# A change to a kernel

A Trainium2 kernel in raw Bass. Each change is traced through the code before it is run; then its result is given, and at the end why.

## The inputs

From the reference program:

~~~python
kernel_name = 'mk_vit_tower_d1_tok_img768_r4_1faef9'
~~~

The reference program's inputs, by name, type and shape:

~~~text
x: float32 [64, 12, 224, 224]
L0_tok_channel_weights: float32 [12, 192]
L0_attn_Wq: float32 [192, 192]
L0_attn_bq: float32 [192]
L0_attn_Wk: float32 [192, 192]
L0_attn_bk: float32 [192]
L0_attn_Wv: float32 [192, 192]
L0_attn_bv: float32 [192]
L0_ffn_w_router: float32 [4, 192]
L0_ffn_gamma1: float32 [192]
L0_ffn_beta1: float32 [192]
L0_ffn_w1: float32 [1344, 192]
L0_ffn_b1: float32 [1344]
L0_ffn_w2: float32 [384, 960]
L0_ffn_b2: float32 [384]
~~~

## The kernel

This version passes the check below. Parts that the changes do not touch are left out, as marked.

~~~python
from contextlib import ExitStack
import numpy as np
import concourse.bass as bass
from concourse import mybir
ALU = mybir.AluOpType
ACT = mybir.ActivationFunctionType
AX = mybir.AxisListType
F32 = mybir.dt.float32
F16 = mybir.dt.float16
C, SIDE, PATCH = 12, 224, 16
GRID = SIDE // PATCH
T = GRID * GRID
HT = T // 2
D = 192
DC = D // 2
E = 4
CAP = T // 2
H, DH = 12, 16
HID = 4 * D
F1 = HID + 3 * D
NF = HID // 128
Z = 2 * C + 1
ZS = Z + 1
U = E * ZS
GRP = 8
QUAD = 4
PAIR = 2
TILES = 3
PLANES = PAIR * C // TILES
# ... lines 30 to 41 stand in the diff
_at = 0
for _name, _w in (("ident", 128), ("plane", TILES * PAIR * C), ("den", 128), ("mask8", 128), ("one13", 128),
                  ("mask4", 4 * 32 + 4 * 5), ("col8", GRP), ("col4", QUAD), ("rep25", 128), ("rep13", 128),
                  ("rep12", 24), ("mask2", 24), ("emask", 2 * E), ("last", U), ("rowsel", GRID), ("half", 16)):
    CONST[_name] = (_at, _w)
    _at += _w
NCONST = _at
def constants():
    c = np.zeros((128, NCONST), np.float32)
    def put(name, a):
        a = np.asarray(a, np.float32)
        at, w = CONST[name]
        c[: a.shape[0], at:at + w] = a.reshape(a.shape[0], w)
    p, q = np.arange(128)[:, None], np.arange(128)[None, :]
    put("ident", p == q)
    plane = np.zeros((PP, TILES, PAIR * C))
    for t in range(TILES):
        for r in range(PP):
            plane[r, t, t * PLANES + r // GRID] = 1
    put("plane", plane)
    put("den", (p // 32 == q // 32) & (p % 32 == DH))
    put("mask8", p // 16 == q // 16)
    put("one13", (p == q) & (p % 16 == 13))
    j = np.arange(148)[None, :]
    put("mask4", np.where(j < 128, p // 32 == j // 32, p // 32 == (j - 128) // 5))
    put("col8", p // 16 == np.arange(GRP)[None, :])
    put("col4", p // 32 == np.arange(QUAD)[None, :])
    put("rep25", (q % 32 == p)[:Z])
    put("rep13", (q % 16 == p)[:13])
    k = np.arange(24)
    put("rep12", (k[None, :] % 12 == np.arange(12)[:, None]))
    put("mask2", k[None, :] // 12 == k[:, None] // 12)
    d = np.arange(DC)[:, None, None] + DC * np.arange(2)[None, :, None]
    put("emask", d < (D >> (E - 1 - np.arange(E)))[None, None, :])
    put("last", (np.arange(U) % ZS == Z)[None, :])
    put("rowsel", p[:PP] % GRID == np.arange(GRID)[None, :])
    put("half", np.full((128, 16), -0.5))
    return c
PIECES = GRID // 2
# ... lines 81 to 86 stand in the diff
    for m in range(GRP // PAIR):
        for t in range(TILES):
            for p in range(PIECES):
                slot = n // EARLY - GRP if n < EARLY * GRP else n - EARLY * GRP
                ops.append((slot, ("pool", m, t, p)))
                n += 1
            ops.append((slot + (1 if slot < 0 else 0.5), ("own_row", m, t)))
            if TILES * m + t + NX < TILES * GRP // PAIR:
                ops.append((slot + (1 if slot < 0 else 0.5), ("fetch", m, t)))
        later = 1 if slot < 0 else 2
        ops.append((slot + later, ("planes", m)))
        ops.append((slot + later + 1, ("tok", m)))
    at = slot + 4
    ops += [(at, ("norm1_scale",)), (at + 2, ("norm1",)), (at + 3, ("norm1_turn",)), (at + 4, ("norm1_key",)),
            (at + 5, ("own_image", 0, 0))]
    at += 6
    for i in range(GRP):
        if i + 1 < GRP:
            ops.append((at + 1.3 * i, ("own_image", i + 1, 0)))
        ops.append((at + 1.3 * i, ("first_max", i)))
    at += 1.3 * GRP
    ops += [(at, ("shift1",)), (at + 1, ("shift1_turn",)), (at + 2, ("shift1_key",)), (at + 3, ("own_image", 0, 1))]
    at += 4
    for i in range(GRP):
        if i + 1 < GRP:
            ops.append((at + i, ("own_image", i + 1, 1)))
        ops.append((at + i, ("first_exp", i)))
        ops.append((at + i + 1.5, ("first_mix", i)))
    for q in range(GRP // QUAD):
        for k, name in enumerate(("stream_sum", "stream", "stream_turn", "stream_norm")):
            ops.append((at + 2 + 4 * q + QUAD - 0.2 + k, (name, q)))
    at += 14
    ops += [(at, ("gate_scale",)), (at + 1, ("gate_logits",)), (at + 3, ("gates",)), (at + 4, ("gate_rows",))]
    for r in range(ROUNDS):
        ops.append((at + 5 + 0.5 * r, ("choose", r)))
    at += 5 + 0.5 * ROUNDS
    ops += [(at + 0.5, ("chosen",)), (at + 1, ("spread",))]
    return sorted(ops, key=lambda o: o[0])
def turn(dg):
    ops = [("turn_u", dg, 0), ("turn_u", dg, 1), ("project", dg, 0)]
    return ops + [("turn_u", dg, i) for i in range(2, GRP)] + [("project", dg, 1)]
def body(with_next):
    ops = []
    slots = {s: [] for s in range(-GRP, H * GRP)}
    if with_next:
        for slot, op in front():
            slots[min(int(np.floor(slot)), H * GRP - 1)].append((op[0], 1) + op[1:])
        ops.append(("load", 1))
    ops.append(("gate8", 0))
    for i in range(GRP):
        ops.append(("hidden", 0, i))
        if i == 0:
            ops.append(("values", 0, 0))
        heads = range(3 * (i - 2), 3 * (i - 2) + 3) if 2 <= i < 6 else ()
        for h in heads:
            ops.append(("peak", 0, 0, h))
        ops += slots[i - GRP]
        if i == 4:
            ops.append(("shift", 0, 0, 0))
        if i == 6:
            ops.append(("shift", 0, 0, 1))
        if i < NRES:
            ops.append(("residual", 0, i))
    for i in range(GRP):
# ... lines 151 to 163 stand in the diff
        if i + 2 < GRP:
            fill[1] = [("project", 0, i + 2)] + fill[1]
        for h in range(H):
            if i + 1 < GRP:
# ... lines 168 to 176 stand in the diff
    ops += rest[2:5]
    for k in range(FC2):
        ops.append(("fc2", 0, GRP - 1, k))
    ops += rest[5:]
    return ops
def ring_of(op):
    name, key = op[0], op[1:]
    if name == "first_mix":
        g, i = key
        k = [("uT", (g, i // QUAD))]
        return (k if i % QUAD == 0 else []), []
    if name == "stream_sum":
        return [], [("uT", key)]
    if name == "hidden":
        ks = [("hid", key + (b,)) for b in range(NF // 2)]
        return ks, ks
    if name == "project":
# ... lines 194 to 202 stand in the diff
        return (ks if k == 0 else []), (ks if k == FC2 - 1 else [])
    if name in ONE_BANK:
        return [(name, key)], [(name, key)]
    return [], []
ONE_BANK = {"planes", "tok", "norm1_turn", "norm1_key", "first_max", "shift1_turn", "shift1_key", "first_exp",
            "stream", "stream_turn", "stream_norm", "gate_rows", "chosen", "turn_u", "residual", "values",
            "shift", "norm"}
def plan_ring(ops):
    place, count, closed_at, open_ = {}, [0] * MISC, [-MISC + s for s in range(MISC)], set()
    for n, op in enumerate(ops):
        opens, closes = ring_of(op)
        for key in opens:
            free = [s for s in range(MISC) if s not in open_]
            slot = min(free, key=lambda s: closed_at[s])
            place[key] = (slot, count[slot])
            count[slot] += 1
            open_.add(slot)
            if key in closes:
                open_.discard(slot)
                closed_at[slot] = 10 * n + 10 + opens.index(key)
        for key in closes:
            if key not in opens:
                open_.discard(place[key][0])
                closed_at[place[key][0]] = 10 * n + 10
    return place, count
LINKS = {"norm1_scale": 2, "norm1": 1, "shift1": 2, "stream": 1, "stream_norm": 2, "gate_logits": 5,
         "gates": 5, "gate_rows": 1, "choose": 2, "spread": 1, "gate8": 5}
def link_count(op):
    if op[0] == "choose" and op[2] == ROUNDS - 1:
        return 4
    return LINKS.get(op[0], 0)
def bass_vit_tower(nc, x, cw, Wq, bq, Wk, bk, Wv, bv, w_router, gamma, beta, w1, b1, w2, b2, consts, out):
    B = x.shape[0]
    NG = B // GRP
    sections = {"pro": [], "loop": body(True), "last": body(False)}
    sections["pro"] = [("load", 0)] + [(op[0], 0) + op[1:] for _, op in front()] + turn(0)
# ... lines 239 to 241 left out
    with ctx:
        def sb(name, shape, dt=F32):
            return ctx.enter_context(nc.sbuf_tensor(name, shape, dt))
        def sem(name):
            return ctx.enter_context(nc.semaphore(name))
# ... lines 247 to 267 left out
        urec = sb("urec", [HT, 2, QUAD])
        z_tok = sb("z_tok", [HT, 2, GRP, 32])
        zT = sb("zT", [128, GRP // QUAD, T])
# ... lines 271 to 283 left out
        qs = sb("qs", [KS + 1, NSTACK, H, T], F16)
        ks = sb("ks", [KS + 1, NSTACK, H, T], F16)
        vals = sb("vals", [HT, 2, 2, H, 32])
        peaks = sb("peaks", [HT, 2, 2, 6])
        shiftT = sb("shiftT", [6, 2, T], F16)
        Pb = sb("Pb", [HT, NP, 2, T])
# ... lines 290 to 292 left out
        oT = sb("oT", [128, 3, T])
# ... lines 294 to 298 left out
        G4 = sb("G4", [128, QUAD, D])
# ... lines 300 to 302 left out
        banks = [ctx.enter_context(nc.psum_tensor(f"bank{b}", [128, 512], F32)) for b in range(8)]
        score_ps = banks[0:2]
        peak_ps = banks[2:4]
        misc_ps = banks[4:8]
# ... lines 307 to 323 left out
        Gc = scratch(Z, D)
        Vp = scratch(C, D)
        w2_pad = both[0:DC, 0:2 * (HID + H * 32)] \
            .rearrange("p (o f) -> p o f", o=2)
        wa_in = Pb[0:DC, :, :, :].rearrange("p a b c -> p (a b c)")[:, 0:3 * 2 * D].rearrange("p (m o d) -> p m o d", m=3, o=2)
        wa_T = UT[0:DC, :, :].rearrange("p i t -> p (i t)")[:, 0:3 * 2 * D].rearrange("p (m o d) -> p m o d", m=3, o=2)
        early = tmp[0:C, :, :, :].rearrange("p a b c -> p (a b c)")
        cw_in = early[:, 0:D]
        cwc = early[:, D:2 * D]
        mean = sb("mean", [Z, 2])
        cwcT = sb("cwcT", [DC, 2, C])
        QKp = sb("QKp", [DC, 2, 2, 13])
        wr_in = wtok[0:E, :, :, :].rearrange("p a b c -> p (a b c)")
        RT = sb("RT", [DC, 2, E])
        GcT = sb("GcT", [DC, 2, Z])
        gb = sb("gb", [DC, 2, 2])
        GgT = sb("GgT", [DC, 2, ZS])
        L = P1[0:DC, :, :, :].rearrange("p a b c -> p (a b c)")[:, 0:2 * U].rearrange("p (c e z) -> p c e z", c=2, e=E)
        b1_in = M[0:1, :]
        b2_in = rden[0:1, :, :].rearrange("p a b -> p (a b)")[:, 0:3 * D].rearrange("p (a b) -> p a b", a=3)
        A_rep = sb("A_rep", [13, 8, 16])
        S_rep = soft[0:Z, :, :].rearrange("p a b -> p (a b)")[:, 0:148]
        S12 = sb("S12", [C, 24])
        w_in = sem("w_in")
        gp_in = sem("gp_in")
        cst_in = sem("cst_in")
        zeroed = sem("zeroed")
        zeroed_dve = sem("zeroed_dve")
        turn_full, turn_free = sem("turn_full"), sem("turn_free")
        su_dve, su_pe, su_act, su_dma = sem("su_dve"), sem("su_pe"), sem("su_act"), sem("su_dma")
        bias_in = sem("bias_in")
        misc_full = [sem(f"misc_full{s}") for s in range(MISC)]
        misc_free = [sem(f"misc_free{s}") for s in range(MISC)]
        peak_full = [sem(f"peak_full{s}") for s in range(2)]
# ... lines 358 to 364 stand in the diff
        tokens_out = sem("tokens_out")
        dve_pow, gp_pow = sem("dve_pow"), sem("gp_pow")
        a_ready, aT_ready, tT_ready = sem("a_ready"), sem("aT_ready"), sem("tT_ready")
        tm_ready = sem("tm_ready")
        max1 = sem("max1")
        x_ready = sem("x_ready")
        P1_ready = sem("P1_ready")
        uT_ready = sem("uT_ready")
        z_ready, zT_ready = sem("z_ready"), sem("zT_ready")
        gates_in, gates_exp = sem("gates_in"), sem("gates_exp")
        prob_ready, sel_rows, sel_ready = sem("prob_ready"), sem("sel_rows"), sem("sel_ready")
        u_ready = sem("u_ready")
        UT_ready = sem("UT_ready")
        hid_ready = sem("hid_ready")
        resid_ready = sem("resid_ready")
        hi_ready, lo_ready = sem("hi_ready"), sem("lo_ready")
        qk_out = sem("qk_out")
        stack_in = [sem(f"stack_in{s}") for s in range(NSTACK)]
        vals_ready = sem("vals_ready")
        peaks_ready = sem("peaks_ready")
        shift_ready = sem("shift_ready")
        shift_in = [sem(f"shift_in{s}") for s in range(2)]
        oT_ready = sem("oT_ready")
        rden_ready, onT_ready = sem("rden_ready"), sem("onT_ready")
        gated, fin_ready = sem("gated"), sem("fin_ready")
        out_done = [sem(f"out_done{s}") for s in range(2)]
        link = sem("link")
        waited = sem("waited")
        block = ctx.enter_context(nc.Block())
        class At:
            def __init__(self, section, g):
                self.section, self.g = section, g
                self.place, self.per = rings[section]
# ... lines 398 to 403 left out
            def uses(self, key):
                slot, k = self.place[key]
                return slot, self.turns * self.loop_per[slot] + self.base[slot] + k
# ... lines 407 to 410 left out
                at = At(section, g)
                for op in sections[section]:
                    if op[0] in steps:
                        steps[op[0]](at, g + op[1], *op[1:])
                    at.links += link_count(op)
            walk("pro", 0)
            if NG > 1:
                with eng.Fori(0, NG - 1) as g:
                    walk("loop", g)
            walk("last", NG - 1)
        def settled(eng):
            eng.sem_inc(waited, 1)
        turns = []
        for m in range(3):
            turns.append(([(wa_in[:, m, o, DC * c:DC * c + DC], DC * (2 * c + o), DC, DC)
                           for c in range(2) for o in range(2)], wa_T[:, m, :, :].rearrange("p c e -> p (c e)")))
        turns.append(([(wr_in[:, DC * c:DC * c + DC], E * c, E, DC) for c in range(2)],
                      RT[:, :, :].rearrange("p c e -> p (c e)")))
        turns.append(([(cwc[:, DC * c:DC * c + DC], C * c, C, DC) for c in range(2)],
                      cwcT[:, :, :].rearrange("p c e -> p (c e)")))
        for c in range(2):
            for f0 in range(0, 11, 4):
                fs = range(f0, min(f0 + 4, 11))
                end = min(128 * (fs[-1] + 1), F1)
                turns.append(([(w1_in[0:min(128, F1 - 128 * f), f, DC * c:DC * c + DC], 128 * (f - f0),
                                min(128, F1 - 128 * f), DC) for f in fs], w1T[:, c, 128 * f0:end]))
        for f0 in range(0, NF + 3, 2):
            fs = range(f0, min(f0 + 2, NF + 3))
            turns.append(([(w2_pad[:, o, 128 * f:128 * f + 128], D * (f - f0) + DC * o, DC, 128)
                           for f in fs for o in range(2)],
                          w2T[:, f0:fs[-1] + 1, :].rearrange("p f o -> p (f o)")))
        turns.append(([(Gc[:, DC * c:DC * c + DC], Z * c, Z, DC) for c in range(2)],
                      GcT[:, :, :].rearrange("p c e -> p (c e)")))
# ... lines 444 to 450 stand in the diff
                sp.dma_start(wa_in[:, m, :, :], w.rearrange("(o p) d -> p o d", p=DC)).then_inc(w_in, 16)
            sp.dma_start(cw_in[:, :], cw).then_inc(w_in, 16)
            sp.dma_start(G[0:C, :], cw).then_inc(w_in, 16)
            sp.dma_start(G[2 * C:Z, :], bv.rearrange("(a d) -> a d", a=1)).then_inc(w_in, 16)
            for m, b in enumerate((bq, bk)):
                for c in range(2):
                    sp.dma_start(QKp[:, m, c, 12:13], b[DC * c:DC * c + DC].rearrange("(p a) -> p a", a=1)) \
                        .then_inc(w_in, 16)
            sp.dma_start(wr_in[:, :], w_router).then_inc(w_in, 16)
            for m, b in enumerate((gamma, beta)):
                for c in range(2):
                    sp.dma_start(gb[:, m, c:c + 1], b[DC * c:DC * c + DC].rearrange("(p a) -> p a", a=1)) \
                        .then_inc(w_in, 16)
            sp.dma_start(w1_in[:, 0:10, :], w1[0:1280, :].rearrange("(f p) d -> p f d", p=128)).then_inc(w_in, 16)
            sp.dma_start(w1_in[0:F1 - 1280, 10, :], w1[1280:F1, :]).then_inc(w_in, 16)
            sp.dma_start(w2_in[:, :, :], w2.rearrange("(o p) f -> p o f", p=DC)).then_inc(w_in, 16)
            sp.dma_start(b1_in, b1.rearrange("(a f) -> a f", a=1)).then_inc(w_in, 16)
            sp.dma_start(b2_in[:, 0:2, :], b2.rearrange("(a o f) -> a o f", a=1, o=2)).then_inc(w_in, 16)
            sp.wait_ge(su_act, 2)
            sp.dma_start(G[C:2 * C, :], Vp).then_inc(su_dma, 16)
            sp.wait_ge(turn_free, NT - 1)
            sp.wait_ge(su_dve, 4)
            sp.dma_start(w2T[DH:DH + 1, NF, :], b2_in[:, 2, :]).then_inc(bias_in, 16)
            def project(at, G_, dg, i):
                n_ = G_ * GRP + i
                sp.wait_ge(hi_ready, 2 * n_ + 2)
                sp.wait_ge(lo_ready, 2 * n_ + 2)
                sp.dma_start(qk_dram[i % 2].rearrange("m s c p t -> p (m s c) t"),
                             qk16[:, :, :, :, :].rearrange("p m s c t -> p (m s c) t")).then_inc(qk_out, 16)
                sp.wait_ge(qk_out, 16 * n_ + 16 + ONE)
                s = i % NSTACK
                for blk, (qp, kp) in enumerate(((0, 0), (0, 1), (1, 0))):
                    for m, st, part in ((0, qs, qp), (1, ks, kp)):
                        sp.dma_start(st[DH * blk:DH * blk + DH, s, :, :],
                                     qk_dram[i % 2, m, part].rearrange("c (h d) t -> d (c h) t", d=DH)) \
                            .then_inc(stack_in[s], 16)
            def shift(at, G_, dg, i, part):
                n_ = G_ * GRP + i
                sp.wait_ge(shift_ready, 2 * n_ + part + 1)
                sp.dma_start(qs[KS:KS + 1, i % NSTACK, 6 * part:6 * part + 6, :],
                             shiftT[:, part, :]).then_inc(shift_in[part], 16)
            def fc2(at, G_, dg, i, k):
                if k == FC2 - 1:
                    n_ = G_ * GRP + i
                    sp.wait_ge(fin_ready, n_ + 1 + ONE)
                    sp.dma_start(out[bass.ds(n_, 1)].rearrange("a (h p) d -> p (a h) d", p=HT),
                                 fin[:, i % 2, :, :]).then_inc(out_done[i % 2], 16)
            run(sp, {"project": project, "shift": shift, "fc2": fc2})
            for s in range(2):
                sp.wait_ge(out_done[s], 16 * B // 2 + ONE)
        @block.tensor
        def _(pe):
            pe.wait_ge(cst_in, 16)
            pe.wait_ge(w_in, 16 * W_LOADS)
            for n_, (parts, dst) in enumerate(turns):
# ... lines 506 to 525 left out
                for src, at_, r, w in parts:
                    mm = pe.transpose(misc_ps[n_ % MISC][0:w, at_:at_ + r], src, ident[0:r, 0:r])
# ... lines 528 to 551 left out
            for n3 in range(3):
                w = F1 // 3
                o = misc_ps[n3][0:U, 0:w]
# ... lines 555 to 563 left out
            def ring(at, *key):
                slot, k = at.uses(key)
                pe.wait_ge(misc_free[slot], k)
                return misc_ps[slot], misc_full[slot]
# ... lines 568 to 583 left out
            def turn_x(at, key, ready, n_):
                ps, full = ring(at, *key)
# ... lines 586 to 615 left out
            def first_mix(at, G_, dg, i):
                j = 32 * (i % QUAD)
                slot, k = at.uses(("uT", (dg, i // QUAD)))
                if i % QUAD == 0:
                    pe.wait_ge(misc_free[slot], k)
                pe.wait_ge(P1_ready, GRP * G_ + i + 1)
                for h in range(2):
                    mm = pe.matmul(misc_ps[slot][j:j + 32, 0:T], a_tok[:, h, i, :], P1[:, i % 2, h, :],
                                   start=(h == 0), stop=(h == 1))
                if i % QUAD == QUAD - 1:
                    mm.then_inc(misc_full[slot], 1)
# ... lines 627 to 632 left out
            def stream_turn(at, G_, dg, q):
                ps, full = ring(at, "stream_turn", (dg, q))
                pe.wait_ge(z_ready, 2 * G_ + q + 1)
                for h in range(2):
                    mm = pe.transpose(ps[:, HT * h:HT * h + HT], z_tok[:, h, QUAD * q:QUAD * q + QUAD, :],
# ... lines 638 to 664 left out
                    mm = pe.transpose(ps[0:U, HT * h:HT * h + HT],
                                      u_tok[:, GRP * h + i, :, :], ident[0:HT, 0:HT])
                mm.then_inc(full, 1)
            def residual(at, G_, dg, i):
                ps, full = ring(at, "residual", (dg, i))
                for h in range(2):
                    mm = pe.matmul(ps[0:HT, D * h:D * h + D], zT[:, i // QUAD, HT * h:HT * h + HT],
                                   G4[:, i % QUAD, :], start=True, stop=True)
                mm.then_inc(full, 1)
            def hidden(at, G_, dg, i):
                pe.wait_ge(UT_ready, GRP * G_ + i + 1)
                for b in range(NF // 2):
                    ps, full = ring(at, "hid", (dg, i, b))
                    for j in range(2):
                        f = 2 * b + j
                        mm = pe.matmul(ps[:, T * j:T * j + T], M[:, 128 * f:128 * f + 128], UT[:, i, :],
                                       start=True, stop=True)
                    mm.then_inc(full, 1)
            def project(at, G_, dg, i):
                pe.wait_ge(UT_ready, GRP * G_ + i + 1)
                for n_, m in enumerate("qk"):
                    ps, full = ring(at, m, (dg, i))
                    for c in range(2):
                        f = HID + D * n_ + DC * c
                        mm = pe.matmul(ps[0:DC, T * c:T * c + T], M[:, f:f + DC], UT[:, i, :],
                                       start=True, stop=True)
                    mm.then_inc(full, 1)
            def values(at, G_, dg, i):
                ps, full = ring(at, "values", (dg, i))
                for h in range(2):
                    mm = pe.matmul(ps[0:HT, D * h:D * h + D], UT[:, i, HT * h:HT * h + HT],
                                   M[:, HID + 2 * D:F1], start=True, stop=True)
                mm.then_inc(full, 1)
# ... lines 698 to 704 stand in the diff
                                   qs[0:KS, i % NSTACK, h, HT * q:HT * q + HT], ks[0:KS, i % NSTACK, h, :],
                                   start=True, stop=True)
                mm.then_inc(peak_full[s], 1)
            def shift(at, G_, dg, i, part):
                ps, full = ring(at, "shift", (dg, i, part))
                pe.wait_ge(peaks_ready, 2 * (GRP * G_ + i) + part + 1)
                for q in range(2):
                    mm = pe.transpose(ps[0:6, HT * q:HT * q + HT], peaks[:, part, q, :], ident[0:HT, 0:HT])
                mm.then_inc(full, 1)
            def score(at, G_, dg, i, h):
                s = h % 2
                if h % 6 == 0:
                    pe.wait_ge(shift_in[h // 6], 16 * (GRP * G_ + i + 1) + ONE)
                pe.wait_ge(score_free[s], 6 * (GRP * G_ + i) + h // 2 + ONE)
                for k in range(2):
                    mm = pe.matmul(score_ps[s][0:HT, T * k:T * k + T],
# ... lines 721 to 741 stand in the diff
                pe.matmul(ps[:, 0:T], const("den"), oT[:, c, :], start=True, stop=True).then_inc(full, 1)
            def fc2(at, G_, dg, i, k):
                slot, n_ = at.uses(("B", (dg, i)))
                if k == 0:
                    pe.wait_ge(misc_free[slot], n_)
                h, parts = k // 3, range(3 * (k % 3), 3 * (k % 3) + 3)
                if k == 2:
                    pe.wait_ge(onT_ready, 3 * (GRP * G_ + i) + 3 + ONE)
                for f in parts:
                    lhs = hid[:, i, f, HT * h:HT * h + HT] if f < NF else onT[:, f - NF, HT * h:HT * h + HT]
                    mm = pe.matmul(misc_ps[slot][0:HT, D * h:D * h + D], lhs, w2T[:, f, :],
                                   start=(f == 0), stop=(f == NF + 2))
                if k == FC2 - 1:
                    mm.then_inc(misc_full[slot], 1)
            run(pe, {"planes": planes, "tok": tok, "norm1_turn": norm1_turn, "norm1_key": norm1_key,
                     "first_max": first_max, "shift1_turn": shift1_turn, "shift1_key": shift1_key,
                     "first_exp": first_exp, "first_mix": first_mix, "stream": stream,
                     "stream_turn": stream_turn, "stream_norm": stream_norm, "gate_rows": gate_rows,
                     "chosen": chosen, "turn_u": turn_u, "residual": residual, "hidden": hidden,
                     "project": project, "values": values, "peak": peak, "shift": shift, "score": score,
                     "mix": mix, "norm": norm, "fc2": fc2})
        @block.scalar
        def _(act):
            for n_, (parts, dst) in enumerate(turns):
                if n_ == NT - 1:
                    act.wait_ge(su_pe, 1)
                    act.copy(QKp[:, :, :, 0:12], banks[0][0:DC, 0:48].rearrange("p (m c k) -> p m c k", m=2, c=2)) \
                        .then_inc(su_act, 1)
                    act.wait_ge(su_pe, 2)
                    act.copy(Vp, banks[1][0:C, 0:D]).then_inc(su_act, 1)
                act.wait_ge(turn_full, n_ + 1)
                rows_ = parts[0][3]
                cols = parts[-1][1] + parts[-1][2]
                act.copy(dst, misc_ps[n_ % MISC][0:rows_, 0:cols]).then_inc(turn_free, 1)
            act.wait_ge(su_pe, 10)
            for n3 in range(3):
                w = F1 // 3
                last = act.copy(M[:, w * n3:w * n3 + w], misc_ps[n3][0:U, 0:w])
            last.then_inc(su_act, 1)
            def ring(at, *key):
                slot, k = at.uses(key)
                act.wait_ge(misc_full[slot], k + 1)
                return misc_ps[slot], misc_free[slot]
# ... lines 785 to 796 left out
            def planes(at, G_, dg, m):
                ps, free = ring(at, "planes", (dg, m))
                evac(planesT[:, :], ps[0:PAIR * C, 0:T], free, planes_out, 4 * G_ + m + 1)
            def evac(dst, src, free, ready, n_):
                act.copy(dst, src).then_inc(ready, 1)
                act.wait_ge(ready, n_)
                act.sem_inc(free, 1)
            def norm1_turn(at, G_, dg):
                ps, free = ring(at, "norm1_turn", (dg,))
                evac(aT[:, :], ps[:, 0:T], free, aT_ready, 2 * G_ + 1)
            def norm1_key(at, G_, dg):
                ps, free = ring(at, "norm1_key", (dg,))
                evac(tT[:, :], ps[:, 0:T], free, tT_ready, 2 * G_ + 1)
            def shift1_turn(at, G_, dg):
                ps, free = ring(at, "shift1_turn", (dg,))
                evac(xT[:, :], ps[:, 0:T], free, aT_ready, 2 * G_ + 2)
            def shift1_key(at, G_, dg):
                ps, free = ring(at, "shift1_key", (dg,))
                act.wait_ge(tm_ready, 2 * GRP * G_ + GRP)
                evac(tT[:, :], ps[:, 0:T], free, tT_ready, 2 * G_ + 2)
            def first_exp(at, G_, dg, i):
# ... lines 818 to 821 left out
                act.sem_inc(free, 1)
            def stream_sum(at, G_, dg, q):
                ps, free = ring(at, "uT", (dg, q))
                evac(uT[:, :], ps[:, 0:T], free, uT_ready, 2 * G_ + q + 1)
            def stream_turn(at, G_, dg, q):
                ps, free = ring(at, "stream_turn", (dg, q))
                evac(zT[:, q, :], ps[:, 0:T], free, zT_ready, 2 * G_ + q + 1)
# ... lines 829 to 831 left out
            def residual(at, G_, dg, i):
                ps, free = ring(at, "residual", (dg, i))
                act.wait_ge(fin_ready, GRP * G_ + max(i - NRES + 1, 0) + ONE)
                for h in range(2):
                    last = act.activation(resid[:, i % NRES, h, :], ps[0:HT, D * h:D * h + D], ACT.Identity,
                                          bias=lg[:, h, i, 4:5], scale=var[:, 5, GRP * h + i:GRP * h + i + 1])
                last.then_inc(resid_ready, 1)
                act.wait_ge(resid_ready, GRP * G_ + i + 1)
                act.sem_inc(free, 1)
            def values(at, G_, dg, i):
                ps, free = ring(at, "values", (dg, i))
                evac(vals[:, i % 2, :, :, 0:DH], ps[0:HT, 0:2 * D].rearrange("p (a h d) -> p a h d", a=2, d=DH),
                     free, vals_ready, GRP * G_ + i + 1)
            def turn_u(at, G_, dg, i):
                ps, free = ring(at, "turn_u", (dg, i))
                evac(UT[:, i, :], ps[0:U, 0:T], free, UT_ready, GRP * G_ + i + 1)
            def hidden(at, G_, dg, i):
                for b in range(NF // 2):
                    ps, free = ring(at, "hid", (dg, i, b))
                    act.activation(hid[:, i, 2 * b:2 * b + 2, :].rearrange("p a b -> p (a b)"),
                                   ps[:, 0:2 * T], ACT.Gelu).then_inc(free, 1)
            def project(at, G_, dg, i):
                n_ = GRP * G_ + i
                act.wait_ge(qk_out, 16 * n_ + ONE)
                for m in range(2):
                    slot, k = at.uses(("qk"[m], (dg, i)))
                    act.wait_ge(misc_full[slot], k + 1)
                    act.copy(qk16[:, m, 0, :, :].rearrange("p c t -> p (c t)"), misc_ps[slot][0:DC, 0:2 * T]) \
                        .then_inc(hi_ready, 1)
            def shift(at, G_, dg, i, part):
                n_ = GRP * G_ + i
                ps, free = ring(at, "shift", (dg, i, part))
                act.wait_ge(shift_in[part], 16 * n_ + ONE)
                evac(shiftT[:, part, :], ps[0:6, 0:T], free, shift_ready, 2 * n_ + part + 1)
            def score(at, G_, dg, i, h):
# ... lines 867 to 882 stand in the diff
                      "gate_logits": gate_exp, "turn_u": turn_u, "residual": residual, "values": values,
                      "hidden": hidden, "project": project, "shift": shift, "score": score, "mix": mix})
        @block.vector
        def _(dve):
            dve.memset(qs[:, :, :, :], 0.0)
            dve.memset(vals[:, :, :, :, :], 1.0)
            dve.memset(z_tok[:, :, :, :], 0.0)
            dve.memset(a_tok[:, :, :, :], 0.0).then_inc(zeroed_dve, 1)
            dve.wait_ge(zeroed_dve, 1)
            dve.memset(a_tok[:, :, :, 12:14], 1.0)
            dve.memset(zs[:, :, :], 1.0)
            dve.memset(A_rep[:, :, :], 0.0)
            dve.memset(S_rep[:, :], 0.0)
            dve.memset(w2_pad, 0.0).then_inc(zeroed_dve, 1)
            dve.wait_ge(zeroed_dve, 2)
            dve.wait_ge(w_in, 16 * W_LOADS)
            dve.wait_ge(cst_in, 16)
            k = 2
            def done(ins):
                nonlocal k
                k += 1
                ins.then_inc(zeroed_dve, 1)
                dve.wait_ge(zeroed_dve, k)
            done(dve.tensor_reduce(mean[0:C, 0:1], cw_in[:, :], AX.X, ALU.add))
            done(dve.tensor_scalar(mean[0:C, 1:2], mean[0:C, 0:1], 1.0 / D, None, ALU.mult))
            dve.tensor_scalar(cwc[:, :], cw_in[:, :], mean[0:C, 1:2], None, ALU.subtract).then_inc(su_dve, 1)
            done(dve.tensor_tensor(w2_pad[:, :, 0:HID], w2_in[:, 0:2, 0:HID], w2_in[:, 2:4, 0:HID], ALU.add))
            for o in range(2):
                last = dve.tensor_tensor(
                    w2_pad[:, o, HID:].rearrange("p (h w) -> p h w", w=32)[:, :, 0:DH],
                    w2_in[:, o, HID:].rearrange("p (h w) -> p h w", w=DH),
                    w2_in[:, 2 + o, HID:].rearrange("p (h w) -> p h w", w=DH), ALU.add)
            last.then_inc(su_dve, 1)
# ... lines 916 to 943 left out
            for j in range(QUAD):
# ... lines 945 to 948 left out
            def ring(at, *key):
                slot, k_ = at.uses(key)
                dve.wait_ge(misc_full[slot], k_ + 1)
                return misc_ps[slot], misc_free[slot]
# ... lines 953 to 970 left out
            def tok(at, G_, dg, m):
# ... lines 972 to 975 left out
                if m == GRP // PAIR - 1:
                    slot, k_ = at.uses(("tok", (dg, m)))
                    dve.wait_ge(misc_free[slot], k_ + 1)
# ... lines 979 to 997 left out
            def shift1(at, G_, dg):
                slot, k_ = at.uses(("first_max", (dg, GRP - 1)))
                dve.wait_ge(misc_free[slot], k_ + 1)
# ... lines 1001 to 1003 left out
                dve.sem_inc(x_ready, 1)
                linked("shift1", 2)
            def stream(at, G_, dg, q):
                i = QUAD * q
                ps, free = ring(at, "stream", (dg, q))
                v = ps[0:HT, 0:256].rearrange("p (h i c) -> p h i c", h=2, i=QUAD)
                chain(at, dve.reciprocal(urec[:, :, :], v[:, :, :, 12]))
                for h in range(2):
                    last = dve.tensor_tensor(z_tok[:, h, i:i + QUAD, C:Z], v[:, h, :, 0:13],
                                             urec[:, h, :].unsqueeze(2).broadcast_to([HT, QUAD, 13]), ALU.mult)
                last.then_inc(z_ready, 1)
                dve.wait_ge(z_ready, 2 * G_ + q + 1)
                dve.sem_inc(free, 1)
                linked("stream", 1)
            def stream_norm(at, G_, dg, q):
                i = QUAD * q
                ps, free = ring(at, "stream_norm", (dg, q))
                v = ps[0:HT, 0:296].rearrange("p (h w) -> p h w", h=2)
                for h in range(2):
                    last = dve.tensor_tensor(tmp[:, h, i:i + QUAD, 0:Z],
                                             v[:, h, 0:128].rearrange("p (i c) -> p i c", i=QUAD)[:, :, 0:Z],
                                             z_tok[:, h, i:i + QUAD, 0:Z], ALU.mult)
                chain(at, last)
                chain(at, dve.tensor_reduce(var[:, 3, :].rearrange("p (h i) -> p h i", h=2)[:, :, i:i + QUAD],
                                            tmp[:, :, i:i + QUAD, 0:Z], AX.X, ALU.add))
                for h in range(2):
                    last = dve.tensor_copy(lg[:, h, i:i + QUAD, :],
                                           v[:, h, 128:148].rearrange("p (i e) -> p i e", i=QUAD))
                last.then_inc(free, 1)
                if q == 1:
                    slot, k_ = at.uses(("stream_norm", (dg, q)))
                    dve.wait_ge(misc_free[slot], k_ + 1)
# ... lines 1036 to 1041 left out
            def gate_logits(at, G_, dg):
# ... lines 1043 to 1047 left out
                dve.sem_inc(gates_in, 1)
# ... lines 1049 to 1053 left out
            def gates(at, G_, dg):
# ... lines 1055 to 1062 left out
                dve.sem_inc(prob_ready, 1)
                linked("gates", 5)
            def gate_rows(at, G_, dg):
                ps, free = ring(at, "gate_rows", (dg,))
                chain(at, dve.tensor_copy(rows[:, :], ps[0:GRP * E, 0:T]))
                dve.sem_inc(free, 1)
                linked("gate_rows", 1)
            def choose(at, G_, dg, r):
# ... lines 1071 to 1076 left out
                if r == ROUNDS - 1:
                    chain(at, dve.tensor_scalar(rows[:, :], rows[:, :], 0.0, None, ALU.is_lt))
                    dve.sem_inc(sel_rows, 1)
                linked("choose", link_count(("choose", 0, r)))
            def chosen(at, G_, dg):
# ... lines 1082 to 1084 left out
                dve.sem_inc(free, 1)
# ... lines 1086 to 1096 left out
            def gates8(at, G_, dg):
# ... lines 1098 to 1100 left out
                dve.wait_ge(gated, GRP * G_ + ONE)
# ... lines 1102 to 1108 left out
            def project(at, G_, dg, i):
                for m in range(2):
                    slot, k_ = at.uses(("qk"[m], (dg, i)))
                    n_ = 2 * (GRP * G_ + i) + m + 1
                    dve.wait_ge(hi_ready, n_)
                    dve.tensor_tensor(qk16[:, m, 1, :, :].rearrange("p c t -> p (c t)"),
                                      misc_ps[slot][0:DC, 0:2 * T],
# ... lines 1116 to 1118 left out
                    dve.sem_inc(misc_free[slot], 1)
            def peak(at, G_, dg, i, h):
# ... lines 1121 to 1123 left out
                dve.tensor_reduce(peaks[:, h // 6, :, h % 6],
                                  peak_ps[s][0:HT, 0:2 * T].rearrange("p (q k) -> p q k", q=2),
                                  AX.X, ALU.max, negate=True).then_inc(peak_free[s], 1)
                if h % 6 == 5:
                    dve.wait_ge(peak_free[s], n_ + ONE)
                    dve.sem_inc(peaks_ready, 1)
            def norm(at, G_, dg, i, c):
                n_ = 3 * (GRP * G_ + i) + c
                ps, free = ring(at, "norm", (dg, i, c))
                dve.wait_ge(onT_ready, n_ + ONE)
                dve.reciprocal(rden[:, c, :], ps[:, 0:T]).then_inc(rden_ready, 1)
                dve.wait_ge(rden_ready, n_ + 1)
                dve.sem_inc(free, 1)
            def fc2(at, G_, dg, i, k_):
                if k_ == FC2 - 1:
                    n_ = GRP * G_ + i
                    ps, free = ring(at, "B", (dg, i))
                    dve.wait_ge(out_done[i % 2], 16 * (GRP // 2 * G_ + i // 2) + ONE)
# ... lines 1142 to 1146 left out
                    last.then_inc(gated, 1)
                    dve.wait_ge(gated, n_ + 1 + ONE)
                    dve.sem_inc(free, 1)
            run(dve, {"pool": pool, "tok": tok, "norm1_scale": norm1_scale, "norm1": norm1,
# ... lines 1151 to 1153 left out
                      "gate8": gates8, "project": project, "peak": peak, "norm": norm, "fc2": fc2})
        @block.gpsimd
        def _(pool_e):
            gp = pool_e
            gp.memset(ks[:, :, :, :], 0.0).then_inc(gp_in, 1)
            gp.wait_ge(gp_in, 1)
            gp.memset(ks[KS:KS + 1, :, :, :], 1.0).then_inc(zeroed, 1)
# ... lines 1161 to 1181 left out
            def own_image(at, G_, dg, i, second):
                if i == 0:
                    gp.wait_ge(tT_ready, 2 * G_ + second + 1)
                if i >= 2:
                    slot, k_ = at.uses((("first_max", "first_exp")[second], (dg, i - 2)))
                    gp.wait_ge(misc_full[slot], k_ + 1)
# ... lines 1188 to 1190 left out
            def norm(at, G_, dg, i, c):
                n_ = 3 * (GRP * G_ + i) + c
                gp.wait_ge(rden_ready, n_ + 1)
                gp.wait_ge(gated, GRP * G_ + i + ONE)
                gp.tensor_tensor(onT[:, c, :], oT[:, c, :], rden[:, c, :], ALU.mult).then_inc(onT_ready, 1)
            def fc2(at, G_, dg, i, k_):
                if k_ == FC2 - 1:
                    n_ = GRP * G_ + i
                    gp.wait_ge(gated, n_ + 1 + ONE)
                    gp.wait_ge(resid_ready, n_ + 1)
                    gp.tensor_tensor(fin[:, i % 2, :, :], fin[:, i % 2, :, :], resid[:, i % NRES, :, :], ALU.add) \
                        .then_inc(fin_ready, 1)
            run(gp, {"own_row": own_row, "norm1_scale": norm1_scale, "gate_scale": gate_scale,
                     "gate_logits": gate_logits, "own_image": own_image, "norm": norm, "fc2": fc2})
# ... lines 1205 to 1207 left out
def kernel(**inputs):
# ... lines 1209 to 1212 left out
    for name in _INS:
        a = np.ascontiguousarray(inputs[name])
        arrays[f"in_{name}_dram"] = a
        args.append(nc.dram_tensor(f"in_{name}_dram", a.shape, mybir.dt.from_np(a.dtype), kind="ExternalInput").ap())
    arrays["in_consts_dram"] = constants()
    args.append(nc.dram_tensor("in_consts_dram", (128, NCONST), F32, kind="ExternalInput").ap())
    shape = (inputs["x"].shape[0], T, D)
    args.append(nc.dram_tensor("out_0_dram", shape, F32, kind="ExternalOutput").ap())
# ... lines 1221 to 1223 left out
~~~

## The check

Each version is built for the chip and then run in the instruction-level simulator with its race detector on. The run must end, and the outputs must be finite and agree with the reference within bounds. A version can fail by a data race, a semaphore race, a deadlock, NaN or inf, wrong values, a read of memory that it has not written, or a refusal by the build. The simulator fills memory that was never written with NaN and refuses most reads of bytes that still belong to an earlier tile.

## Change 1, to the kernel above

~~~diff
--- before.py
+++ after.py
@@ -30,12 +30,12 @@
 PP = PLANES * GRID
 XROW = PATCH * SIDE
 NX = 3
-NSTACK = 4
+NSTACK = 3
 KS = 96
 MISC = 4
 ONE = 1
 W_LOADS = 20
-NP = 4
+NP = 8
 NRES = 4
 REPLACED = -1.0
 CONST = {}
@@ -81,6 +81,7 @@
 ROUNDS = -(-CAP // 8)
 EARLY = 5
 FC2 = 6
+MIX_LAG = 5
 def front():
     ops = []
     n = 0
@@ -151,13 +152,13 @@
         fill = [slots[H * i + h] for h in range(H)]
         if i:
             fill[0] = [("shift", 0, i, 1)] + fill[0] if i else fill[0]
-            fill[1] = [("norm", 0, i - 1, 2)] + fill[1]
+            fill[3] = [("norm", 0, i - 1, 2)] + fill[3]
             for k in range(FC2):
-                fill[2 + k] = [("fc2", 0, i - 1, k)] + fill[2 + k]
+                fill[3 + k] = [("fc2", 0, i - 1, k)] + fill[3 + k]
             if i - 1 + NRES < GRP:
                 fill[9] = fill[9] + [("residual", 0, i - 1 + NRES)]
         fill[8] = fill[8] + [("norm", 0, i, 0)]
-        fill[10] = fill[10] + [("norm", 0, i, 1)]
+        fill[11] = fill[11] + [("norm", 0, i, 1)]
         if i + 1 < GRP:
             fill[7] = [("shift", 0, i + 1, 0)] + fill[7]
             fill[10] = [("values", 0, i + 1)] + fill[10]
@@ -168,9 +169,11 @@
                 ops.append(("peak", 0, i + 1, h))
             ops.append(("score", 0, i, h))
             ops += fill[h]
-            if h:
-                ops.append(("mix", 0, i, h - 1))
-        ops.append(("mix", 0, i, H - 1))
+            if h in (MIX_LAG, QUAD + MIX_LAG):
+                ops.append(("mix", 0, i, h // QUAD - 1))
+            if i and h == MIX_LAG - 4:
+                ops.append(("mix", 0, i - 1, H // QUAD - 1))
+    ops.append(("mix", 0, GRP - 1, H // QUAD - 1))
     rest = turn(1) if with_next else []
     ops += rest[:2]
     ops.append(("norm", 0, GRP - 1, 2))
@@ -194,9 +197,8 @@
         ks = [("q", key), ("k", key)]
         return ks, ks
     if name == "mix":
-        g, i, h = key
-        k = [("O", (g, i, h // 4))]
-        return (k if h % 4 == 0 else []), (k if h % 4 == 3 else [])
+        ks = [("O", key)]
+        return ks, ks
     if name == "fc2":
         g, i, k = key
         ks = [("B", (g, i))]
@@ -358,7 +360,7 @@
         peak_free = [sem(f"peak_free{s}") for s in range(2)]
         score_full = [sem(f"score_full{s}") for s in range(2)]
         score_free = [sem(f"score_free{s}") for s in range(2)]
-        probs_used = [sem(f"probs_used{s}") for s in range(NP)]
+        mixed = sem("mixed")
         x_in = [sem(f"x_in{s}") for s in range(NX)]
         pooled, masked = sem("pooled"), sem("masked")
         planes_out = sem("planes_out")
@@ -444,7 +446,7 @@
         NT = len(turns)
         @block.sync
         def _(sp):
-            for s in [*peak_free, *score_free, *probs_used, *shift_in, *out_done, qk_out, gated, onT_ready, fin_ready]:
+            for s in [*peak_free, *score_free, *shift_in, *out_done, qk_out, gated, onT_ready, fin_ready]:
                 sp.sem_inc(s, ONE)
             sp.dma_start(cst[:, :], consts).then_inc(cst_in, 16)
             for m, w in enumerate((Wq, Wk, Wv)):
@@ -698,7 +700,7 @@
             def peak(at, G_, dg, i, h):
                 s = h % 2
                 if h == 0:
-                    pe.wait_ge(stack_in[i % NSTACK], 96 * (2 * G_ + i // NSTACK + 1))
+                    pe.wait_ge(stack_in[i % NSTACK], 96 * (len(range(i % NSTACK, GRP, NSTACK)) * G_ + i // NSTACK + 1))
                 pe.wait_ge(peak_free[s], 6 * (GRP * G_ + i) + h // 2 + ONE)
                 for q in range(2):
                     mm = pe.matmul(peak_ps[s][0:HT, T * q:T * q + T],
@@ -721,21 +723,19 @@
                                    ks[:, i % NSTACK, h, HT * k:HT * k + HT], qs[:, i % NSTACK, h, :],
                                    start=True, stop=True)
                 mm.then_inc(score_full[s], 1)
-            def mix(at, G_, dg, i, h):
-                slot, k = at.uses(("O", (dg, i, h // 4)))
-                if h % 4 == 0:
-                    pe.wait_ge(misc_free[slot], k)
-                if h == 0:
+            def mix(at, G_, dg, i, c):
+                ps, _ = ring(at, "O", (dg, i, c))
+                if c == 0:
                     pe.wait_ge(vals_ready, GRP * G_ + i + 1)
-                pe.wait_ge(score_free[h % 2], 6 * (GRP * G_ + i) + h // 2 + 1 + ONE)
-                j = 32 * (h % 4)
+                for s in range(2):
+                    pe.wait_ge(score_free[s], 6 * (GRP * G_ + i) + 2 * c + 2 + ONE)
                 for q in range(2):
-                    mm = pe.matmul(misc_ps[slot][j:j + 32, 0:T], vals[:, i % 2, q, h, :], Pb[:, h % NP, q, :],
-                                   start=(q == 0), stop=(q == 1))
-                mm.then_inc(probs_used[h % NP], 1)
-                if h % 4 == 3:
-                    pe.wait_ge(probs_used[h % NP], 3 * (GRP * G_ + i) + h // NP + 1 + ONE)
-                    pe.sem_inc(misc_full[slot], 1)
+                    for j in range(QUAD):
+                        h = QUAD * c + j
+                        mm = pe.matmul(ps[32 * j:32 * j + 32, 0:T], vals[:, i % 2, q, h, :], Pb[:, h % NP, q, :],
+                                       start=(q == 0), stop=(q == 1))
+                        if q == 1:
+                            mm.then_inc(mixed, 1)
             def norm(at, G_, dg, i, c):
                 ps, full = ring(at, "norm", (dg, i, c))
                 pe.wait_ge(oT_ready, 3 * (GRP * G_ + i) + c + 1)
@@ -867,16 +867,15 @@
                 s = h % 2
                 n_ = GRP * G_ + i
                 act.wait_ge(score_full[s], 6 * n_ + h // 2 + 1)
-                act.wait_ge(probs_used[h % NP], 3 * n_ + h // NP + ONE)
                 act.activation(Pb[:, h % NP, :, :].rearrange("p a b -> p (a b)"), score_ps[s][0:HT, 0:2 * T],
                                ACT.Exp, scale=float(DH) ** -0.5).then_inc(score_free[s], 1)
-            def mix(at, G_, dg, i, h):
-                if h % 4 == 3:
-                    c = h // 4
-                    n_ = GRP * G_ + i
-                    ps, free = ring(at, "O", (dg, i, c))
-                    act.wait_ge(onT_ready, 3 * n_ + c + ONE)
-                    evac(oT[:, c, :], ps[:, 0:T], free, oT_ready, 3 * n_ + c + 1)
+            def mix(at, G_, dg, i, c):
+                n_ = 3 * (GRP * G_ + i) + c
+                slot, k = at.uses(("O", (dg, i, c)))
+                act.wait_ge(mixed, QUAD * (n_ + 1))
+                act.sem_inc(misc_full[slot], 1)
+                act.wait_ge(onT_ready, n_ + ONE)
+                evac(oT[:, c, :], misc_ps[slot][:, 0:T], misc_free[slot], oT_ready, n_ + 1)
             run(act, {"load": load, "fetch": fetch, "planes": planes, "norm1_turn": norm1_turn,
                       "norm1_key": norm1_key, "shift1_turn": shift1_turn, "shift1_key": shift1_key,
                       "first_exp": first_exp, "stream_sum": stream_sum, "stream_turn": stream_turn,
~~~

### Trace

1. The diff in order:
 - `NSTACK` 4→3: slots of `qs`, `ks`, `stack_in`, index `i % NSTACK`. `NP` 4→8: slots of `Pb`, index `h % NP`.
 - `MIX_LAG = 5` is new.
 - `body`: `norm(i-1,2)` moves from fill 1 to 3, `fc2(i-1,k)` from fills 2..7 to 3..8, `norm(i,1)` from 10 to 11.
 - `mix` becomes one op per four heads: c=0 after h=5, c=1 after h=9, and c=2 of image i-1 after h=1 of image i; the last image's c=2 comes after its loop.
 - `ring_of`: `O` opens and closes in one op.
 - `probs_used` is dropped, `mixed` is added, and the sync seeding loses `probs_used`.
 - PE `peak` gets a new `stack_in` count.
 - PE `mix` does eight matmuls in four quadrants of one misc bank.
 - ACT `score` loses its `probs_used` wait; ACT `mix` waits on `mixed` and raises `misc_full`.

2. Space. One stack slot costs 12*196*2 = 4704 bytes in each of `qs` and `ks`, so the two together shrink by 9408. `Pb` grows by 4*2*196*4 = 6272. The net is 3136 bytes less. `wa_in` takes the first 1152 of now 3136 elements of `Pb`, so it still fits.

3. Stack counts. Slot 0 holds images 0, 3, 6; slot 1 holds 1, 4, 7; slot 2 holds 2, 5. `len(range(i % NSTACK, GRP, NSTACK))` gives 3, 3, 2. Each image sends 6 DMAs of 16 = 96. Image 5 in group 0: 96*(0+1+1)=192, its slot's second fill. Image 0 in group 1: 96*(3+0+1)=384, the fourth. The counts agree.

4. Can the DMA of a new image overwrite a stack still being read? `project(i+2)` stands in fill 1 of image i and uses slot (i-1)%3. PE has by then issued `score(i,1)`, and `score(i,0)` and `score(i,1)` waited for `score_free` 6n+1 on both semaphores, so all scores of i-1 were evacuated. At the group end `project(1,1)` uses slot 1, last read by image 7. `mix(7,2)` precedes it and waits `score_free[s]` at 6n+4+2+1 = 6n+7, all twelve heads. The DMA follows `hi_ready`, which follows that projection. Closed. Row 96 of `qs`, written by `shift` for i+1, was last read by scores of i-2, also closed.

5. PSUM groups in `mix`. For q=0 the four j open quadrants 0, 32, 64, 96 of one bank, then q=1 accumulates. The Trainium skill's PSUM page states that the zero region is one bank times the quadrants written, and groups in different quadrants are independent. Each `start` therefore clears only its own quadrant. Closed.

6. `mixed`. Four increments per chunk, and ACT waits `QUAD * (n_ + 1)` with n_ = 3*(8G+i)+c. Image 0: 4, 8, 12; image 1, c=0: 16. PE matmuls complete in order, so each threshold covers the whole chunk. ACT then raises `misc_full[slot]` once and frees the bank after the `oT_ready` wait. The next PE use of that bank waits `misc_free`, so the two increment sources are ordered. Closed.

7. Order of norm and fc2. Image i-1, c=2: mix after h=1, norm in fill 3, `fc2` k=2 in fill 5 waiting `onT_ready` 3n+3+1. The gpsimd norm precedes it in the list. `norm(i,0)` in fill 8 is appended after `fc2(i-1,5)`, so `gated` can reach its wait. ACT `mix(i,0)` at h=5 waits for onT of (i-1,2), whose norm is in fill 3. No cycle appears. `vals[(i+1)%2]` is rewritten at h=10 by ACT, which has already waited on `mixed` for `mix(i-1,2)`. Closed.

8. `Pb` within an image. Heads 0..7 take slots 0..7 and heads 8..11 take slots 0..3. ACT writes head 8 after h=5's `mix(i,0)`, where it waited `mixed` for chunk 0, so slots 0..3 are free. Heads 4..7 of the next image follow ACT's wait for chunk 1 at h=9. Those closures stand.

9. `Pb` across images. Does anything protect heads 8..11 of image i-1 until `mix(i-1,2)` reads them? Take i=1. The list runs `score(1,0)`, fill 0, `peak(2,1)`, `score(1,1)`, fill 1, `mix(0,2)`. The head index is not continued across images: head 0 of image 1 uses `h % NP` = 0, and head 8 of image 0 used 8 % 8 = 0. Likewise heads 1 and 9 share slot 1.
 - ACT's order: exp(0,11), exp(1,0) into slot 0, exp(1,1) into slot 1, and only then `mix(0,2)` with `act.wait_ge(mixed, 12)`. Its last earlier wait on `mixed` was 8, chunk 1 of image 0.
 - exp(1,0) waits only `score_full[0]` ≥ 6+0+1 = 7, given by PE's `score(1,0)`, issued before the chunk 2 matmuls. The removed line `act.wait_ge(probs_used[h % NP], ...)` was the guard.

10. Could the PE side order the read against that write? `mix(0,2)` waits `score_free[s]` ≥ 0+4+2+1 = 7. With the seed of 1 that means six evacuations, image 0's own. exp(1,0) would make it 8, and PE does not wait for 8. Ring waits between concern misc banks closed earlier; `shift(1,1)`, whose ACT evacuation follows exp(1,0), is the newest closed bank when `project(3)` picks the oldest ones. Even an accidental order through some bank would put exp(1,0) before the matmul, so head 8 would be mixed with head 0's probabilities of the next image. No order keeps the old bytes until the read.

11. The same collision recurs for every i from 1 to 7. Image 7's chunk 2 stands before the next group's ops and escapes it. Slots 2 and 3 are written after ACT's `mixed` wait for chunk 2 and are safe.

12. Weighing. The certain fault is ACT's write of `Pb[:, 0]` and `Pb[:, 1]` for image i against PE's `mix(i-1,2)` reading the same slots, with no semaphore between them. Wrong values would follow, but the race detector meets the unordered pair first, around the start of image 1. The stack, ring, PSUM and `mixed` changes hold on the printed lines. The forecast is a data race on `Pb`, with wrong values as the second candidate.

Verdict before the run: it fails with a data race (chance of passing: 4 in 100).

### Result

The version failed with a data race.

~~~text
RaceCondition: Single-core race (core 0)
READ(Pb) without proper synchronization with prior op WRITE(Pb) which is Activation instruction #133, but this READ is only synchronized with Activation instructions through #132.
Prior Instruction I-4897 : ACT Activation wait:S[score_full0]>=R[Activation_tmp_4894] out=[dt.float32@Pb_set:[[3136, 98], [1, 392]]] in=[dt.float32@bank0_set:[[512, 98], [1, 392]], 0, 0.25, 0] func=ActivationFunctionType.Exp  update:S[score_free0]++1
Current Instruction I-1297 :  PE Matmult wait:S[score_free1]>=R[PE_tmp_1293] out=[dt.float32@bank6_set:[[512, 32], [1, 196]]] in=[dt.float32@Pb_set:[[3136, 98], [1, 196]], dt.float32@vals_set+256:[[1536, 98], [1, 32]]] start_tensor_calc=True stop_tensor_calc=False tile_size=(128, 32) tile_position=(0, 0) 
~~~

## Trying a fix

Step 9 found it. `Activation instruction #133`, waiting on `score_full0`, is exp(1,0). The read, `tile_position=(0, 0)` with `vals_set+256`, is head 8 in `mix(0,2)`. Both address `Pb` slot 0. The slot number must continue across images, in writer and reader alike.

~~~diff
--- before.py
+++ after.py
@@ -733,5 +733,5 @@
                     for j in range(QUAD):
                         h = QUAD * c + j
-                        mm = pe.matmul(ps[32 * j:32 * j + 32, 0:T], vals[:, i % 2, q, h, :], Pb[:, h % NP, q, :],
+                        mm = pe.matmul(ps[32 * j:32 * j + 32, 0:T], vals[:, i % 2, q, h, :], Pb[:, (H * i + h) % NP, q, :],
                                        start=(q == 0), stop=(q == 1))
                         if q == 1:
@@ -868,5 +868,5 @@
                 n_ = GRP * G_ + i
                 act.wait_ge(score_full[s], 6 * n_ + h // 2 + 1)
-                act.activation(Pb[:, h % NP, :, :].rearrange("p a b -> p (a b)"), score_ps[s][0:HT, 0:2 * T],
+                act.activation(Pb[:, (H * i + h) % NP, :, :].rearrange("p a b -> p (a b)"), score_ps[s][0:HT, 0:2 * T],
                                ACT.Exp, scale=float(DH) ** -0.5).then_inc(score_free[s], 1)
             def mix(at, G_, dg, i, c):
~~~

Chunks now alternate between two halves of `Pb`. Each overwrite comes two chunks later, after ACT's `mixed` wait: heads 0 to 3 after the previous image's chunk 1, heads 4 to 7 after its chunk 2, heads 8 to 11 after their own image's chunk 0. A group has 24 chunks, so loop turns start on the same half. Space and counts are unchanged. The remaining risk is a second fault in the stack or ring changes, hidden so far. Chance of passing: 90 in 100.

The patched version passed the check.

The run confirms that the two hunks together end the race with both pieces of `Pb` still in use; the patched version was not run on a chip. It is a cure: it changes addresses, adds no wait and keeps the delayed `mix`. Raising `NP` to 12 would also keep the slots apart, for 6272 more bytes per partition, but the printed lines do not show the room.

## Why change 1 failed

A slot that one compute engine reads and another rewrites may be rewritten only after a wait or a barrier that covers its last read. Before the change the `probs_used` wait gave that for each slot, and with 12 heads on 4 slots the restart at each image kept the rotation whole. With 8 slots it does not. A chip would be harmed: PE can multiply head 8's values by the next image's probabilities, and the code orders nothing against it.

The trace in hindsight. The forecast was right, for the right cause. Step 9 decided it, and step 10's count of 7 on `score_free` holds. The message agrees with step 10: the read is synchronized only up to the Activation instruction before the write. The patched version, which keeps the other edits, supports the closures on stack counts, quadrant accumulation, `mixed` and the norm order in the simulator. The recurrence at later images in step 11 was not run as a separate case.

To carry over. When a consumer is delayed past the start of the next image and its per-slot release semaphore is removed, compute the slot of the last unread heads and of the next image's first heads, and where they meet look for a wait that orders the read before the rewrite. A slot index that restarts per image reuses some slot after fewer heads than there are slots when the head count is not a multiple of the slot count; here slot 0 comes back after 4 heads, not 8.
